# A change to a kernel

A Trainium2 kernel in Tile for eight cores. Each change is traced through the code before it is run; then its result is given, and at the end why.

## The inputs

From the reference program:

~~~python
kernel_name = 'mk_rec_standalone_d1_rec_r8_5ce131'
_drawn_inputs = setup_float32
def setup_float32(seed: int=0):
    np.random.seed(seed)
    _w = jnp.asarray
    def _rec_inputs():
        import jax
        import jax.numpy as jnp
        _rk = jax.random.key(0)
        r_inputs = -0.00171016 + 1.00035 * jax.random.normal(jax.random.fold_in(_rk, 1), (512, 40, 32), jnp.float32)
        return r_inputs
    r_inputs = _rec_inputs()
    def _L0_rec_setup():
        import jax, jax.numpy as jnp
        import numpy as np
        B, F0, K = (256, 40, 32)
        CIN_SIZE = [200, 200]
        def _cin(inputs, params):
            Bb, F0_, Kk = inputs.shape
            res = inputs
            outs = []
            for wq, wk, wv, cw in params:
                x0_wk = inputs * wk
                x0_wv = inputs * wv
                xi_wq = res * wq
                phi = jnp.einsum('bfk,bgk->bkfg', x0_wk, xi_wq)
                alpha = jax.nn.softmax(phi, axis=2)
                x = alpha * jnp.transpose(x0_wv, (0, 2, 1))[:, :, :, None]
                x = x.reshape(Bb, Kk, -1)
                out = jnp.einsum('bkc,cj->bjk', x, cw[0])
                outs.append(out)
                res = out
            cat = jnp.concatenate(outs, axis=1)
            return cat.sum(axis=-1)
        key = jax.random.key(0)
        ks = jax.random.split(key, 1 + 4 * len(CIN_SIZE))
        field_num = [F0] + CIN_SIZE
        d = {'inputs': jax.random.normal(ks[0], (B, F0, K), dtype=jnp.float32)}
        for i in range(len(CIN_SIZE)):
            d[f'wq{i}'] = jax.random.normal(ks[1 + 4 * i], (1, field_num[i], K), dtype=jnp.float32) * 0.05
            d[f'wk{i}'] = jax.random.normal(ks[2 + 4 * i], (1, F0, K), dtype=jnp.float32) * 0.05
            d[f'wv{i}'] = jax.random.normal(ks[3 + 4 * i], (1, F0, K), dtype=jnp.float32) * 0.05
            lim = (6.0 / (F0 * field_num[i] + field_num[i + 1])) ** 0.5
            d[f'cw{i}'] = jax.random.uniform(ks[4 + 4 * i], (1, F0 * field_num[i], field_num[i + 1]), minval=-lim, maxval=lim, dtype=jnp.float32)
        return d
    _L0_rec_all = _L0_rec_setup()
    _L0_rec_in = {k: v for k, v in _L0_rec_all.items() if k in ('wq0', 'wk0', 'wv0', 'cw0', 'wq1', 'wk1', 'wv1', 'cw1')}
    del _L0_rec_all
    return {'r_inputs': r_inputs, 'L0_rec_wq0': _L0_rec_in['wq0'], 'L0_rec_wk0': _L0_rec_in['wk0'], 'L0_rec_wv0': _L0_rec_in['wv0'], 'L0_rec_cw0': _L0_rec_in['cw0'], 'L0_rec_wq1': _L0_rec_in['wq1'], 'L0_rec_wk1': _L0_rec_in['wk1'], 'L0_rec_wv1': _L0_rec_in['wv1'], 'L0_rec_cw1': _L0_rec_in['cw1']}
def setup_float32(seed=0):
    import zlib
    import numpy as np
    out = dict(_drawn_inputs(seed))
    spreads = {}
    factors = {'L0_rec_wq0': 8.0, 'L0_rec_wk0': 8.0, 'L0_rec_wq1': 64.0, 'L0_rec_wk1': 64.0}
    for name, (base, spread) in spreads.items():
        noise = np.random.default_rng([zlib.crc32(name.encode()), seed]).standard_normal(out[name].shape)
        drawn = base * np.exp(spread * noise) if base else spread * noise
        out[name] = jnp.asarray(drawn.astype(out[name].dtype))
    for name, factor in factors.items():
        out[name] = (out[name] * factor).astype(out[name].dtype)
    return out
def setup_inputs():
    return {k: jnp.asarray(v).astype(jnp.bfloat16) for k, v in setup_float32(0).items()}
~~~

## The kernel

This version passes the check below.

~~~python
import numpy as np
import concourse.bass as bass
import concourse.tile as tile
from concourse import mybir
BF = mybir.dt.bfloat16
F32 = mybir.dt.float32
AF = mybir.ActivationFunctionType
OP = mybir.AluOpType
AX = mybir.AxisListType
def input_shard_spec():
    return {"r_inputs": (("core_a", "core_b", "hbm"), None, None)}
def _consts():
    p = np.arange(128)
    kk = np.arange(16)
    c32 = np.arange(32)
    c16 = np.arange(16)
    cols = {}
    cols["I"] = np.eye(128)
    cols["mkk"] = np.repeat((p[:, None] % 16 == kk[None, :]), 10, axis=1)
    cols["mk16"] = (p[:, None] % 16 == kk[None, :])
    cols["m8"] = (np.arange(40)[None, :] % 8 == p[:, None] // 16)
    cols["SA"] = (p[:, None] % 32 == p[None, :] % 32)
    cols["SB"] = (p[:, None] % 8 == p[None, :] % 8)
    cols["SC"] = (p[:, None] % 8 == p[None, :] % 8) & (p[:, None] < 96)
    for u in range(2):
        cols[f"dK{u}"] = (c32[None, :] == u * 16 + p[:, None] % 16)
    for b2 in range(2):
        cols[f"sb{b2}"] = (c16[None, :] == (p[:, None] % 8) * 2 + b2)
    cols["Z"] = np.zeros((128, 32))
    names, arrs, off = {}, [], 0
    for n, a in cols.items():
        names[n] = (off, a.shape[1])
        arrs.append(a.astype(np.float32))
        off += a.shape[1]
    tb = np.concatenate(arrs, axis=1)
    f = {}
    f["mfj"] = (p[:, None] // 32 == np.arange(4)[None, :])
    f["sgn"] = np.where((p[:, None] // 16) % 2 == 1, -1.0, 1.0)
    f["sC"] = (p[:, None] % 32 == c16[None, :])
    fn, fa, off = {}, [], 0
    for n, a in f.items():
        fn[n] = (off, a.shape[1])
        fa.append(a.astype(np.float32))
        off += a.shape[1]
    return names, tb, fn, np.concatenate(fa, axis=1)
def kernel(tc, ins, outs):
    nc = tc.nc
    import contextlib
    import ml_dtypes
    V, S, T, G = nc.vector, nc.scalar, nc.tensor, nc.gpsimd
    Q = nc.sync
    x = ins["r_inputs"]
    out = outs[0]
    cn, ctab, fn, ftab = _consts()
    ctab_d = nc.inline_tensor(ctab.astype(ml_dtypes.bfloat16), name="ctab")
    ftab_d = nc.inline_tensor(ftab, name="ftab")
    def v(t, off, *dims, p0=0, pn=None):
        base = t[:]
        ps, pc = base.ap[0]
        pn = pc - p0 if pn is None else pn
        return bass.AP(base.tensor, base.offset + p0 * ps + off, [[ps, pn]] + [list(q) for q in dims])
    def d(t, off, *dims):
        base = t[:]
        return bass.AP(base.tensor, base.offset + off, [list(q) for q in dims])
    with contextlib.ExitStack() as es:
        P = lambda name, bufs, **kw: es.enter_context(tc.tile_pool(name=name, bufs=bufs, **kw))
        cp = P("cp", 1)
        hp = P("hp", 2)
        qp = P("qp", 2)
        ep = P("ep", 1)
        dp = P("dp", 1, space=bass.MemoryType.DRAM)
        big = P("big", 3, space=bass.MemoryType.PSUM)
        aux = P("aux", 2, space=bass.MemoryType.PSUM)
        S.preload_act_table_set("natural_log_exp_and_others")
        ct = cp.tile([128, ctab.shape[1]], BF, name="ct")
        ft = cp.tile([128, ftab.shape[1]], F32, name="ft")
        xn = cp.tile([80, 32, 32], BF, name="xn")
        wn = cp.tile([80, 5, 32], BF, name="wn")
        wqn = cp.tile([100, 2, 32], BF, name="wqn")
        def C(n, p0=0, pn=128):
            o, w = cn[n]
            return ct[p0:p0 + pn, o:o + w]
        def CB(n, *dims):
            a = C(n)
            return bass.AP(a.tensor, a.offset, [list(a.ap[0])] + [list(q) for q in dims])
        def F(n, j=0, w=1):
            o, _ = fn[n]
            return ft[:, o + j:o + j + w]
        Q.dma_start(out=xn[:, 0:8, :], in_=d(x, 0, [32, 80], [2560, 8], [1, 32]))
        S.dma_start(out=ct[:], in_=ctab_d[:])
        Q.dma_start(out=wn[0:40, 0, :], in_=ins["L0_rec_wk0"][0, :, :])
        S.dma_start(out=ft[:], in_=ftab_d[:])
        Q.dma_start(out=wn[0:40, 1, :], in_=ins["L0_rec_wq0"][0, :, :])
        S.dma_start(out=wn[0:40, 3, :], in_=ins["L0_rec_wk1"][0, :, :])
        for b2 in range(2):
            Q.dma_start(out=wn[b2 * 40:b2 * 40 + 40, 2, :], in_=ins["L0_rec_wv0"][0, :, :])
        S.dma_start(out=wn[0:40, 4, :], in_=ins["L0_rec_wv1"][0, :, :])
        Q.dma_start(out=xn[:, 8:32, :], in_=d(x, 16 * 1280, [32, 80], [2560, 24], [1, 32]))
        S.dma_start(out=wqn[:], in_=d(ins["L0_rec_wq1"], 0, [32, 100], [3200, 2], [1, 32]))
        cw0a = cp.tile([128, 10, 200], BF, name="cw0a")
        cw0b = cp.tile([128, 3, 200], BF, name="cw0b")
        cw1a = cp.tile([128, 50, 200], BF, name="cw1a")
        cw1b = cp.tile([80, 20, 200], BF, name="cw1b")
        vsel = [cp.tile([128, 8, 192], BF, name=f"vsel{i}") for i in range(2)]
        dB = cp.tile([128, 32 * 160], BF, name="dB")
        qba = cp.tile([128, 32, 4, 32], BF, name="qba")
        qbb = cp.tile([128, 32, 4, 8], BF, name="qbb")
        mine = cp.tile([128, 400], BF, name="mine")
        G.memset(cw0b[96:128, :, :], 0.0)
        C0 = (0, 3, 6, 7)
        cw0 = ins["L0_rec_cw0"]
        cw1 = ins["L0_rec_cw1"]
        for fj in range(4):
            G.dma_start(out=v(cw0a, 0, [200, 10], [1, 200], p0=32 * fj, pn=32),
                        in_=d(cw0, fj * 80000, [200, 32], [8000, 10], [1, 200]))
        Bd = dp.tile([8, 40, 200], BF, name="Bd")
        G.dma_start(out=d(Bd, 0, [200, 40], [8000, 8], [1, 200]), in_=d(cw0, 6400, [8000, 40], [200, 8], [1, 200]))
        for c in range(4):
            o, n = (0, 600) if c < 3 else (400, 200)
            G.dma_start(out=v(cw0b, o, [1, n], p0=32 * c, pn=32),
                        in_=d(Bd, C0[c] * 200 + o, [2000, 4], [8000, 8], [1, n]))
        for t in vsel:
            G.memset(t[:], 0.0)
        G.memset(mine[:], 0.0)
        Vd = dp.tile([4, 4, 40, 128], BF, name="Vd")
        Wd = dp.tile([4, 4, 4, 4, 384], BF, name="Wd")
        Qd = [dp.tile([8, 128, 200], BF, name=f"Qd{h}") for h in range(4)]
        Rd = [dp.tile([128, 200], BF, name=f"Rd{q}") for q in range(16)]
        Xd = [dp.tile([16, 64, 200], BF, name=f"Xd{h}") for h in range(4)]
        wt = {}
        def weights0():
            wd = hp.tile([40, 4, 2, 8, 16], BF, name="wd", tag="xd", bufs=1)
            V.tensor_copy(v(wd, 0, [128, 4], [16, 8], [1, 16]), v(wn, 0, [16, 4], [0, 8], [1, 16], pn=40))
            V.tensor_copy(v(wd, 512, [128, 4], [16, 8], [1, 16]), v(wn, 96, [16, 4], [0, 8], [1, 16], pn=40))
            wis = aux.tile([128, 512], F32, name="aux")
            for wi, w in enumerate((0, 2)):
                for i in range(4):
                    kh, b2 = divmod(i, 2)
                    T.matmul(wis[32 * i:32 * i + 32, wi * 40:wi * 40 + 40], lhsT=v(wd, (w * 2 + kh) * 128, [1, 32]),
                             rhs=C("I", 0, 40)[:, 0:40], start=True, stop=True, skip_group_check=True)
            wks = cp.tile([128, 2, 40], F32, name="wks")
            V.tensor_scalar(wks[:], v(wis, 0, [40, 2], [1, 40]), F("sgn"), None, OP.mult)
            wps = aux.tile([128, 512], F32, name="aux")
            for w in (1, 3):
                for kh in range(2):
                    T.matmul(wps[:, (w * 2 + kh) * 40:(w * 2 + kh) * 40 + 40], lhsT=v(wd, (w * 2 + kh) * 128, [1, 128]),
                             rhs=C("I", 0, 40)[:, 0:40], start=True, stop=True)
            wq0s = cp.tile([128, 2, 2, 40], BF, name="wq0s")
            V.tensor_scalar(wq0s[:], v(wps, 80, [40, 2], [0, 2], [1, 40]), F("sgn"), None, OP.mult)
            wv1m = cp.tile([128, 2, 2, 2, 40], BF, name="wv1m")
            for g in range(2):
                V.tensor_tensor(wv1m[:, g], v(wps, 240, [40, 2], [0, 2], [1, 40]), CB("m8", [0, 2], [0, 2], [1, 40]), OP.mult)
            wt.update(wks=wks, wq0s=wq0s, wv1m=wv1m)
        def weights1():
            wqd = hp.tile([100, 2, 2, 16, 8], BF, name="wqd", tag="xd", bufs=1)
            V.tensor_copy(v(wqd, 0, [128, 4], [8, 16], [1, 8]), v(wqn, 0, [16, 4], [1, 16], [0, 8]))
            wqp = aux.tile([128, 512], F32, name="aux")
            for gh in range(2):
                for kh in range(2):
                    T.matmul(wqp[:, kh * 200 + gh * 100:kh * 200 + gh * 100 + 100], lhsT=v(wqd, (gh * 2 + kh) * 128, [1, 128]),
                             rhs=C("I", 0, 100)[:, 0:100], start=True, stop=True)
            wq1r = cp.tile([128, 400], BF, name="wq1r")
            V.tensor_copy(wq1r[:], wqp[:, 0:400])
            wt["wq1r"] = wq1r
        st = {}
        def vload(h0, n):
            for h in range(h0, h0 + n):
                vn = hp.tile([80, 2, 16, 8], BF, name="vn")
                V.tensor_tensor(v(vn, 0, [128, 2], [1, 8], [8, 16]), v(xn, h * 256, [16, 2], [32, 8], [1, 16]),
                                v(wn, 64, [16, 2], [0, 8], [1, 16]), OP.mult)
                Q.dma_start(out=d(Vd, h * 20480, [128, 80], [10240, 2], [1, 128]), in_=vn[:])
            for c in range(4):
                Q.dma_start(out=d(Wd, c * 24576 + h0 * 1536, [384, n * 4], [6144, 4], [1, 384]),
                            in_=d(Vd, h0 * 20480 + C0[c] * 128, [5120, n * 4], [1280, 4], [1, 384]))
        def vread(h):
            vxa = hp.tile([128, 4, 10, 128], BF, name="vxa", bufs=1)
            for i in range(4):
                Q.dma_start(out=v(vxa, i * 1280, [1, 1280]), in_=d(Vd, h * 20480 + i * 5120, [1280, 4], [0, 32], [1, 1280]))
            vxb = hp.tile([128, 4, 384], BF, name="vxb", bufs=1)
            Q.dma_start(out=v(vxb, 0, [1, 1536]), in_=d(Wd, h * 1536, [6144, 16], [0, 8], [1, 1536]))
            st["vx", h] = vxa, vxb
        def prep(h):
            wks, wq0s = wt["wks"], wt["wq0s"]
            xd = hp.tile([80, 8, 2, 8, 16], BF, name="xd", tag="xd", bufs=1)
            V.tensor_copy(v(xd, 0, [128, 16], [16, 8], [1, 16]), v(xn, h * 256, [16, 16], [0, 8], [1, 16]))
            yield
            xi = aux.tile([128, 512], F32, name="aux")
            for g in range(8):
                for i in range(4):
                    kh, b2 = divmod(i, 2)
                    T.matmul(xi[32 * i:32 * i + 32, g * 40:g * 40 + 40], lhsT=v(xd, (g * 2 + kh) * 128, [1, 32]),
                             rhs=C("I", 0, 80)[:, b2 * 40:b2 * 40 + 40], start=True, stop=True, skip_group_check=True)
            xr = hp.tile([128, 32, 40], BF, name="xr", bufs=3)
            q0 = hp.tile([128, 32, 40], BF, name="q0", bufs=1)
            a0s = hp.tile([128, 8, 40], BF, name="a0s", bufs=1)
            a1d = hp.tile([128, 8, 40, 2], BF, name="a1d", bufs=3)
            def amake(l):
                tmp = hp.tile([128, 8, 40], F32, name="atmp", bufs=2)
                V.tensor_tensor(tmp[:], v(xi, 0, [40, 8], [1, 40]), v(wks, l * 40, [0, 8], [1, 40]), OP.mult)
                mx = hp.tile([128, 8], F32, name="amx", bufs=2)
                V.tensor_reduce(mx[:], tmp[:], AX.X, OP.max)
                if l == 0:
                    V.tensor_tensor(a0s[:], tmp[:], v(mx, 0, [1, 8], [0, 40]), OP.subtract)
                else:
                    V.tensor_tensor(a1d[:], v(tmp, 0, [40, 8], [1, 40], [0, 2]), v(mx, 0, [1, 8], [0, 40], [0, 2]), OP.subtract)
            amake(0)
            yield
            for g0, n in ((0, 3), (3, 3), (6, 2)):
                xp = aux.tile([128, 512], F32, name="aux")
                for u in range(n * 4):
                    g, i = divmod(g0 * 4 + u, 4)
                    kh, b2 = divmod(i, 2)
                    T.matmul(xp[:, u * 40:u * 40 + 40], lhsT=v(xd, (g * 2 + kh) * 128, [1, 128]),
                             rhs=C("I", 0, 80)[:, b2 * 40:b2 * 40 + 40], start=True, stop=True)
                S.copy(v(xr, g0 * 160, [1, n * 160]), xp[:, 0:n * 160])
                V.tensor_tensor(v(q0, g0 * 160, [160, n], [1, 160]), v(xr, g0 * 160, [160, n], [1, 160]),
                                v(wq0s, 0, [0, n], [1, 160]), OP.mult)
                if g0 == 0:
                    amake(1)
                yield
            ab = aux.tile([128, 512], F32, name="aux")
            for i in range(4):
                for fj in range(4):
                    T.matmul(ab[32 * fj:32 * fj + 32, i * 80:i * 80 + 80], lhsT=C("I")[:, 32 * i:32 * i + 32],
                             rhs=v(a0s, fj * 10, [40, 8], [1, 10]), start=True, stop=True, skip_group_check=True)
            aB = hp.tile([128, 8, 4, 10], BF, name="aB", bufs=1)
            V.tensor_copy(v(aB, 0, [10, 4], [40, 8], [1, 10]), v(ab, 0, [80, 4], [10, 8], [1, 10]))
            yield
            st["xr", h], st["a1d", h] = xr, a1d
            st["e0", h] = (ep.tile([128, 4, 10, 128], BF, name="e0a", bufs=2), ep.tile([128, 4, 3, 128], BF, name="e0b", bufs=2))
            for hh in range(2):
                V.tensor_tensor(v(dB, hh * 2560, [160, 16], [10, 16], [1, 10]), v(aB, hh * 160, [10, 16], [0, 16], [1, 10]),
                                CB("mkk", [0, 16], [10, 16], [1, 10]), OP.mult)
                for fj in range(4):
                    V.tensor_scalar(v(qba, hh * 2048 + fj * 32, [128, 16], [1, 32]), v(q0, hh * 640, [40, 16], [1, 32]),
                                    F("mfj", fj), 0.0, OP.mult, OP.max)
                for fj in range(4):
                    V.tensor_scalar(v(qbb, hh * 512 + fj * 8, [32, 16], [1, 8]), v(q0, hh * 640 + 32, [40, 16], [1, 8]),
                                    F("mfj", fj), 0.0, OP.mult, OP.max)
                yield
        def l0unit(h, hh, u):
            e0a, e0b = st["e0", h]
            L = big.tile([128, 2, 512], F32, name="big")
            if u < 4:
                i = u
                for j in range(2):
                    for w in range(2):
                        blk = (hh * 4 + j * 2 + w) * 4 + i
                        T.matmul(v(L, j * 512 + w, [32, 10], [2, 16]), lhsT=v(qba, blk * 128, [1, 128]),
                                 rhs=v(dB, blk * 160, [1, 10], [10, 16]), start=True, stop=True, skip_group_check=True)
                S.activation(v(e0a, i * 1280 + hh * 4, [2, 2], [8, 160], [1, 2]), v(L, 0, [512, 2], [2, 160], [1, 2]), AF.Exp)
            else:
                for i in range(4):
                    for g in range(4):
                        blk = (hh * 4 + g) * 4 + i
                        for c in range(4):
                            T.matmul(v(L, i * 256 + g, [64, 3], [4, 16], p0=32 * c, pn=32), lhsT=v(qbb, blk * 32, [1, 32]),
                                     rhs=v(dB, blk * 160 + C0[c], [1, 3], [10, 16]), start=True, stop=True, skip_group_check=True)
                S.activation(v(e0b, hh * 4, [384, 4], [8, 48], [1, 4]), v(L, 0, [256, 4], [4, 48], [1, 4]), AF.Exp)
        def l0rest(h):
            e0a, e0b = st["e0", h]
            vxa, vxb = st["vx", h]
            wq1r = wt["wq1r"]
            r0 = hp.tile([128, 2, 512], BF, name="r0", bufs=1)
            for ty in range(2):
                sp = aux.tile([128, 512], F32, name="aux")
                nf = 10 if ty == 0 else 3
                for f in range(nf):
                    m = C("SA") if ty == 0 else C("SC" if f < 2 else "SB")
                    src = v(e0a, f * 128, [1280, 4], [1, 128]) if ty == 0 else v(e0b, f * 128, [384, 4], [1, 128])
                    T.matmul(sp[:], lhsT=m, rhs=src, start=(f == 0), stop=(f == nf - 1))
                    if f % 4 == 3:
                        yield
                yield
                ls = hp.tile([128, 512], F32, name="ls", bufs=1)
                S.activation(ls[:], sp[:], AF.Ln)
                S.activation(r0[:, ty, :], ls[:], AF.Exp, scale=-1.0)
                yield
            def norm(i):
                V.tensor_tensor(e0a[:, i], e0a[:, i], v(r0, i * 128, [0, 10], [1, 128]), OP.mult)
                V.tensor_tensor(e0a[:, i], e0a[:, i], vxa[:, i], OP.mult)
            norm(0)
            yield
            V.tensor_tensor(e0b[:], e0b[:], v(r0, 512, [128, 4], [0, 3], [1, 128]), OP.mult)
            V.tensor_tensor(e0b[:], e0b[:], v(vxb, 0, [384, 4], [1, 384]), OP.mult)
            yield
            o0 = hp.tile([128, 4, 200], BF, name="o0", bufs=1)
            qs = hp.tile([128, 4, 2, 200], BF, name="qs", bufs=1)
            for i2 in range(2):
                O = aux.tile([128, 512], F32, name="aux")
                for w in range(2):
                    i = i2 * 2 + w
                    if i:
                        norm(i)
                    yield
                    for n in range(13):
                        l, r = (e0a[:, i, n, :], cw0a[:, n, :]) if n < 10 else (e0b[:, i, n - 10, :], cw0b[:, n - 10, :])
                        T.matmul(O[:, w * 200:w * 200 + 200], lhsT=l, rhs=r, start=(n == 0), stop=(n == 12), skip_group_check=True)
                        if n == 6:
                            yield
                    yield
                V.tensor_copy(o0[:, 2 * i2:2 * i2 + 2, :], v(O, 0, [200, 2], [1, 200]))
                qq = hp.tile([128, 2, 200], BF, name="qq", bufs=1)
                V.tensor_tensor(qq[:], o0[:, 2 * i2:2 * i2 + 2, :], v(wq1r, i2 * 200, [0, 2], [1, 200]), OP.mult)
                V.tensor_scalar(v(qs, i2 * 800, [400, 2], [1, 200]), qq[:], 0.0, None, OP.max)
                V.tensor_scalar(v(qs, i2 * 800 + 200, [400, 2], [1, 200]), qq[:], -1.0, 0.0, OP.mult, OP.max)
            Q.dma_start(out=d(Qd[h], 0, [200, 128], [25600, 8], [1, 200]), in_=v(qs, 0, [200, 8], [1, 200]))
            q1 = hp.tile([128, 8, 200], BF, name="q1")
            Q.dma_start(out=v(q1, 0, [1, 1600]), in_=d(Qd[h], 0, [1600, 128], [1, 1600]))
            st["q1", h] = q1
            yield
            pp = aux.tile([128, 512], F32, name="aux")
            for i in range(4):
                T.matmul(pp[32 * h:32 * h + 16, 0:200], lhsT=C(f"sb{i % 2}"), rhs=o0[:, i, :], start=(i == 0), stop=(i == 3))
            V.tensor_copy(mine[32 * h:32 * h + 16, 0:200], pp[32 * h:32 * h + 16, 0:200])
        def l1pre(q):
            h, ql = divmod(q, 4)
            a1d, xr = st["a1d", h], st["xr", h]
            d1 = qp.tile([128, 2, 40, 16], BF, name="d1")
            V.tensor_tensor(v(d1, 0, [16, 80], [2, 8], [1, 2]), v(a1d, ql * 160, [2, 80], [0, 8], [1, 2]),
                            CB("mk16", [0, 80], [2, 8], [1, 2]), OP.mult)
            st["d1", q] = d1
            st["e1", q] = ep.tile([128, 2, 4, 5, 200], BF, name="e1", bufs=3)
        def l1pair(q, n):
            h, ql = divmod(q, 4)
            q1, d1, e1 = st["q1", h], st["d1", q], st["e1", q]
            def lmm(o, g, i, f5):
                T.matmul(o, lhsT=v(d1, g * 640 + f5 * 128, [1, 128], p0=32 * i, pn=32),
                         rhs=v(q1, (ql * 2 + g) * 200, [1, 200], p0=32 * i, pn=32), start=True, stop=True, skip_group_check=True)
            Ls = [big.tile([128, 2, 512], F32, name="big") for _ in range(2)]
            for f in range(2):
                for i in range(4):
                    g, f5 = (n // 2, n % 2 * 2 + f) if n < 4 else (f, 4)
                    lmm(Ls[i // 2][:, i % 2, f * 200:f * 200 + 200], g, i, f5)
            for j in range(2):
                if n < 4:
                    S.activation(v(e1, n // 2 * 4000 + j * 2000 + n % 2 * 400, [1000, 2], [1, 400]),
                                 v(Ls[j], 0, [512, 2], [1, 400]), AF.Exp)
                else:
                    S.activation(v(e1, j * 2000 + 800, [1000, 2], [4000, 2], [1, 200]),
                                 v(Ls[j], 0, [512, 2], [200, 2], [1, 200]), AF.Exp)
        def l1rest(q):
            h, ql = divmod(q, 4)
            e1, xr = st["e1", q], st["xr", h]
            vs = vsel[q % 2]
            sp = aux.tile([128, 512], F32, name="aux")
            for f5 in range(5):
                for b2 in range(2):
                    for t in range(4):
                        T.matmul(sp[32 * t:32 * t + 32, 0:200], lhsT=C(f"dK{b2}"),
                                 rhs=v(e1, (t * 2 + b2) * 1000 + f5 * 200, [1, 200]),
                                 start=(f5 == 0 and b2 == 0), stop=(f5 == 4 and b2 == 1), skip_group_check=True)
                if f5 == 2:
                    yield
            yield
            ls = qp.tile([128, 200], F32, name="ls1")
            S.activation(ls[:], sp[:, 0:200], AF.Ln)
            r1 = qp.tile([128, 200], BF, name="r1")
            S.activation(r1[:], ls[:], AF.Exp, scale=-1.0)
            Q.dma_start(out=d(Rd[q], 0, [200, 8], [1600, 16], [1, 200]), in_=r1[:])
            rr = qp.tile([128, 8, 200], BF, name="rr")
            Q.dma_start(out=v(rr, 0, [1, 1600]), in_=d(Rd[q], 0, [0, 8], [1600, 16], [1, 1600]))
            V.tensor_tensor(v(vs, 0, [192, 8], [40, 5], [1, 8]), v(xr, ql * 320, [40, 8], [8, 5], [1, 8]),
                            v(wt["wv1m"], 0, [40, 8], [8, 5], [1, 8]), OP.mult)
            yield
            yield
            yield
            for t in range(4):
                V.tensor_tensor(v(e1, t * 2000, [1000, 2], [200, 5], [1, 200]), v(e1, t * 2000, [1000, 2], [200, 5], [1, 200]),
                                v(rr, t * 400, [200, 2], [0, 5], [1, 200]), OP.mult)
                yield
            kp = aux.tile([128, 512], F32, name="aux")
            for f5 in range(4):
                for kh in range(2):
                    for b in range(4):
                        blk = b // 2 * 4 + kh * 2 + b % 2
                        T.matmul(kp[32 * b:32 * b + 32, 0:200], lhsT=v(vs, blk * 192 + f5 * 32, [1, 32]),
                                 rhs=v(e1, blk * 1000 + f5 * 200, [1, 200]),
                                 start=(f5 == 0 and kh == 0), stop=(f5 == 3 and kh == 1), skip_group_check=True)
                if f5 == 1:
                    yield
            for kh in range(2):
                for b in range(4):
                    blk = b // 2 * 4 + kh * 2 + b % 2
                    T.matmul(kp[32 * b:32 * b + 32, 200:400], lhsT=v(vs, blk * 192 + 160, [1, 32]),
                             rhs=v(e1, blk * 1000 + 800, [1, 200]),
                             start=(kh == 0), stop=(kh == 1), skip_group_check=True)
            yield
            xs = qp.tile([128, 2, 200], BF, name="xs")
            V.tensor_copy(xs[:], kp[:, 0:400].rearrange("p (a b) -> p a b", a=2))
            for a in range(2):
                Q.dma_start(out=d(Xd[h], ql * 4 * 12800 + a * 6400, [12800, 4], [1, 6400]), in_=xs[:, a, :])
            if ql == 3:
                yield
                yield from fin(h)
        def fin(h):
            xa = hp.tile([128, 16, 50], BF, name="xa", bufs=1)
            xb = hp.tile([80, 16, 20], BF, name="xb", bufs=1)
            Q.dma_start(out=v(xa, 0, [50, 16], [1, 50]), in_=d(Xd[h], 0, [50, 128], [12800, 16], [1, 50]))
            Q.dma_start(out=v(xb, 0, [20, 16], [1, 20]), in_=d(Xd[h], 6400, [20, 80], [12800, 16], [1, 20]))
            yield
            yield
            yield
            fp = aux.tile([128, 512], F32, name="aux")
            for i in range(4):
                T.matmul(fp[32 * i:32 * i + 32, 0:200], lhsT=C("Z"), rhs=cw1a[:, 0, :], start=True, stop=False, skip_group_check=True)
            seq = [[("a", c) for c in range(50) if c % 4 == i] + [("b", c) for c in range(20) if c % 4 == i] for i in range(4)]
            for n in range(max(len(s) for s in seq)):
                for i in range(4):
                    if n >= len(seq[i]):
                        continue
                    ty, c = seq[i][n]
                    if ty == "a":
                        lhsT, rhs = v(xa, c, [50, 16]), cw1a[:, c, :]
                    else:
                        lhsT, rhs = v(xb, c, [20, 16]), cw1b[:, c, :]
                    T.matmul(fp[32 * i:32 * i + 16, 0:200], lhsT=lhsT, rhs=rhs, start=False, stop=(n == len(seq[i]) - 1),
                             skip_group_check=True)
                if n % 5 == 4:
                    yield
            yield
            fs = hp.tile([128, 200], F32, name="fs", bufs=1)
            V.tensor_copy(fs[:], fp[:, 0:200])
            f2 = aux.tile([128, 512], F32, name="aux")
            T.matmul(f2[32 * h:32 * h + 16, 0:200], lhsT=F("sC", 0, 16), rhs=fs[:], start=True, stop=True)
            V.tensor_copy(mine[32 * h:32 * h + 16, 200:400], f2[32 * h:32 * h + 16, 0:200])
        bg = []
        def step(n=1):
            for _ in range(n):
                for g in list(bg):
                    try:
                        next(g)
                    except StopIteration:
                        bg.remove(g)
        def run(g):
            for _ in g:
                pass
        def l0units(h):
            for hh in range(2):
                for u in range(5):
                    yield l0unit(h, hh, u)
        with contextlib.nullcontext():
            weights0()
            run(prep(0))
            for _ in l0units(0):
                pass
            vload(0, 1)
            vread(0)
            weights1()
            r = l0rest(0)
            run(r)
            run(prep(1))
            for _ in l0units(1):
                pass
            vload(1, 3)
            vread(1)
            G.dma_start(out=v(cw1a, 0, [1, 10000]), in_=d(cw1, 0, [10000, 128], [1, 10000]))
            G.dma_start(out=v(cw1b, 0, [1, 4000]), in_=d(cw1, 32 * 40000, [4000, 80], [1, 4000]))
            bg.append(l0rest(1))
            step(8)
            units = []
            for q in range(16):
                l1pre(q)
                for n in range(5):
                    l1pair(q, n)
                    if units:
                        for _ in range(2):
                            if units:
                                l0unit(*units.pop(0))
                        if not units:
                            bg.append(l0rest(st["cur"]))
                    step()
                bg.append(l1rest(q))
                if q in (0, 4):
                    h = 2 + q // 4
                    st["cur"] = h
                    bg.append(prep(h))
                if q in (2, 6):
                    vread(2 + (q - 2) // 4)
                    units = [(2 + (q - 2) // 4, hh, u) for hh in range(2) for u in range(5)]
            step(60)
        every = hp.tile([128, 8, 400], BF, name="every", tag="vxa", bufs=1)
        with tc.collective(replica_groups=[list(range(8))], shared_outs=[every[:]], sems=1) as cc:
            (recv,) = cc.sems
            cc.remote_dma_broadcast_einops(every[:], mine[:], remote_sem=recv, repeat="R p f -> S p R f")
            cc.wait_inc(recv, 16, acquire=[every[:]])
        for h in range(4):
            nc.sync.dma_start(out=d(out, h * 16 * 400, [400, 16], [64 * 400, 8], [1, 400]),
                              in_=v(every, 0, [400, 8], [1, 400], p0=32 * h, pn=16))
~~~

## The check

Each version is built for the chip and then run in the instruction-level simulator with its race detector on. The run must end, and the outputs must be finite and agree with the reference within bounds. A version can fail by a data race, a semaphore race, a deadlock, NaN or inf, wrong values, a read of memory that it has not written, or a refusal by the build. The simulator fills memory that was never written with NaN and refuses most reads of bytes that still belong to an earlier tile. Tile gives a tile its slot at its first write; tiles of one tag take their slots in the order in which the code first writes them, while other ready work may be reordered; a deadlock over slots is found when the kernel is built.

## Change 1, to the kernel above

~~~diff
--- before.py
+++ after.py
@@ -439,7 +439,7 @@
             for hh in range(2):
                 for u in range(5):
                     yield l0unit(h, hh, u)
-        with contextlib.nullcontext():
+        with tc.manual_schedule(engines={mybir.EngineType.PE, mybir.EngineType.Activation}):
             weights0()
             run(prep(0))
             for _ in l0units(0):
~~~

### Trace

1. There is one hunk. `with contextlib.nullcontext():` becomes `with tc.manual_schedule(engines={mybir.EngineType.PE, mybir.EngineType.Activation}):`, around everything from `weights0()` to `step(60)`. No buffer, shape, index or semaphore is altered. What changes is the freedom to reorder PE and Activation work. The tags this touches are the PSUM ones, `aux` (bufs=2) and `big` (bufs=3).

2. Legality. The names used are engine enums. The body of `manual_schedule` is not printed; its name and argument say that these two engines keep the written order, and the rest rests on that reading. Vector, GpSimd and the DMA queues stay reorderable.

3. Space. `aux` tiles are `[128, 512]` F32, which is 2 KiB, one bank each. `big` tiles take two banks, so 3×2 + 2 = 8 banks, the whole PSUM per the Trainium skill's page on PSUM. No spare slot exists.

4. Question: can the written order put a third `aux` first write on PE while both holders still need later PE matmuls? The generators in `bg` are interleaved, so each must be counted by yields.
 - `l0rest`: `sp` is written in resumptions 1–3 and 5. The first `O` is first written in resumption 10 (n = 0..6) and gets its last matmul in 14. It is copied out in 15.
 - `l1rest`: `sp` is written in 1–2 and read by Ln in 3. `kp` is first written in 10 (yield at `if f5 == 1`), finished in 11 and copied out in 12.
 - `prep`: `xi` is written in 2. The `xp` tiles are written in 3, 4 and 5, and `ab` in 6.

5. First trips. `step(8)` takes `l0rest(1)` to resumption 8; q=0 gives 9–13. At q=1, n=1, the first O is copied, `sp` of `l1rest(0)` is live and `xi` starts, so two are held. At n=2 the second `O` starts while `sp` and `xi` are held, a third. `sp` is already fully written, and its Ln on Activation has no unfinished PE work before it, so it frees. Then `xp` of `prep(2)` needs `xi` freed; `amake(1)`, on Vector, is written later but does not depend on `xp`, and Vector may move it. This place closes.

6. Next place: q=4, n=0. `kp` of `l1rest(1)` receives its last matmuls, `sp` of `l0rest(2)` is half done, and `sp` of `l1rest(3)` starts. The `kp` copy `V.tensor_copy(xs[:], ...)` is Vector work on finished data, so a slot frees without a later PE instruction. This also closes.

7. Middle trip: q=5. `units` was filled at the end of q=2 and empties at q=3, n=4, where `bg.append(l0rest(st["cur"]))` precedes that trip's `step()`. Hence `l0rest(2)` does resumption 1 at q=3 n=4, 2–6 in q=4 and 7–11 in q=5. `l1rest(3)`, appended after q=3, does 1–5 in q=4 and 6–10 in q=5. `prep(3)`, appended after q=4, does 1–5 in q=5. The order in `bg` is `l0rest(2)`, `l1rest(3)`, `l1rest(4)`, `prep(3)`.
 - n=2: `sp` of `l1rest(4)` is read; `xi` and the first `xp` are live, and `amake(1)` releases `xi`.
 - n=3: resumption 10 of `l0rest(2)` first writes `O`; `xp` for (3, 3) is written and copied by Activation. `O` remains.
 - n=4: `l0rest(2)` 11 finishes `w=0` only. `l1rest(3)` 10 first writes `kp` with f5 0 and 1. Both slots are held. Then `prep(3)` 5 issues the `xp` matmul for (6, 2).

8. What would free a slot there? `O` needs its `w=1` matmuls, resumptions 13 and 14, at q=6 n=1 and n=2. `kp` needs f5 2, 3 and 4, resumption 11, at q=6 n=0. All are PE instructions written after the blocked `xp` matmul. With PE held in written order they cannot pass it, and it cannot start without a slot. Unlike steps 5 and 6, no Vector or Activation instruction can break this: a copy-out cannot precede the accumulations it reads.

9. Under the original `nullcontext`, the scheduler could bring `kp`'s remaining matmuls forward, free its slot, and then write `xp`. The changed line removes exactly that.

10. Remaining place: `l1pair` takes two `big` tiles and `l0unit` one, all consumed by the Exp written directly after, so `big` does not add a cycle.

11. Weighing: data paths and arithmetic are unchanged, so races or wrong values are unlikely. The cycle at q=5, n=4 does not depend on timing. The forecast is a slot deadlock on `aux`, found when the kernel is built.

Verdict before the run: it deadlocks (chance of passing: 5 in 100).

### Result

The version deadlocked.

~~~text
concourse.bass_interp.DeadlockException: Deadlock detected!
Tile vxb_2562 (needed by I-2563, InstDMACopy from kernel.py::180) is waiting for a slot of tag 'vxb' (without tag= or offset=, a tile's tag is its name) of pool 'hp' (bufs=1); all of that tag's slots are held by vxb_1526.
Tile vxa_2557 (needed by I-2558, InstDMACopy from kernel.py::178) is waiting for a slot of tag 'vxa' (without tag= or offset=, a tile's tag is its name) of pool 'hp' (bufs=1); all of that tag's slots are held by vxa_1521.
Tile e1_1530 (needed by I-1541, InstActivation from kernel.py::337) is waiting for a slot of tag 'e1' (without tag= or offset=, a tile's tag is its name) of pool 'ep' (bufs=3); all of that tag's slots are held by e1_1005, e1_1093, e1_1324.
Tile big_1549 (needed by I-1550, InstMatmult from kernel.py::249) is waiting for a slot of tag 'big' (without tag= or offset=, a tile's tag is its name) of pool 'big' (bufs=3); all of that tag's slots are held by big_1531, big_1532, big_1543.
Tile d1_2052 (needed by I-2053, InstTensorTensor from kernel.py::320) is waiting for a slot of tag 'd1' (without tag= or offset=, a tile's tag is its name) of pool 'qp' (bufs=2); all of that tag's slots are held by d1_1528, d1_1875.
If the tiles on a line above must be live at the same time, raise bufs= for their tag or give some of them another tag.
Core 0, ins I-1542, InstActivation from kernel.py::337 deadlocked waiting for instruction I-1541, InstActivation from kernel.py::337 to start in instruction I-1542
Core 0, ins I-1548, InstActivation from kernel.py::251 deadlocked waiting for instruction I-1542, InstActivation from kernel.py::337 to start in instruction I-1548
Core 0, ins I-1551, InstMatmult from kernel.py::249 deadlocked waiting for instruction I-1550, InstMatmult from kernel.py::249 to start in instruction I-1551
Core 0, ins I-1552, InstMatmult from kernel.py::249 deadlocked waiting for instruction I-1551, InstMatmult from kernel.py::249 to start in instruction I-1552
[cut]
~~~

## Trying a fix

`e1_1530` belongs to q=3; `e1_1005`, `e1_1093`, `e1_1324` are q=0, 1, 2. The `yield` under `if f5 == 1:` splits `kp`: `l1rest(0)` finishes reading `e1_1005` in resumption 11, at q=3, n=0, after both `l0unit` calls. On PE those reads stand behind I-1550, whose `big_1549` needs a slot; `big_1531`, `big_1532`, `big_1543` await Exps from I-1541 on, which needs the `e1` slot. The `manual_schedule` line closes this cycle. A whole `kp` in resumption 10 ends reading one step earlier. It also cures steps 7 and 8 of the trace; a larger `e1` would not. `fin` has the same slip: `fp` spans four resumptions beside the second `O` of `l0rest(2)` when `sp` of `l1rest(6)` starts at q=7, n=0, so its group loses its `yield` too.

~~~diff
--- before.py
+++ after.py
@@ -378,6 +378,4 @@
                                  rhs=v(e1, blk * 1000 + f5 * 200, [1, 200]),
                                  start=(f5 == 0 and kh == 0), stop=(f5 == 3 and kh == 1), skip_group_check=True)
-                if f5 == 1:
-                    yield
             for kh in range(2):
                 for b in range(4):
@@ -417,6 +415,4 @@
                     T.matmul(fp[32 * i:32 * i + 16, 0:200], lhsT=lhsT, rhs=rhs, start=False, stop=(n == len(seq[i]) - 1),
                              skip_group_check=True)
-                if n % 5 == 4:
-                    yield
             yield
             fs = hp.tile([128, 200], F32, name="fs", bufs=1)
~~~

Each `kp` and `fp` is then completed in one resumption, so Vector can empty it before the next `aux` first write. Recounted, no such write meets two tiles that need later PE work; `e1` of q-3 is last read at q-1, n=4. No buffer grows and no arithmetic changes. The remaining risk is a miscount where `prep`, `l0rest` and `l1rest` overlap, or an unseen rule of `manual_schedule`. Passing is likely. Chance of passing: 84 in 100.

The patched version passed the check.

The run confirms that the build finds no deadlock and the values hold; nothing ran on a chip. The patch cures the fault for the check and keeps the written order of both engines. It gives up the interleaving of the `kp` and `fp` groups with the pairs' matmuls. Neither hunk was run alone, so the `fp` cycle rests on the count.

## Why change 1 failed

The rule comes from the code and the message: with PE and Activation in written order, the instruction that releases a slot must not stand behind one which the wait for that slot holds up. For `aux` the same rule asks that at most one of its two tiles still need later PE work when a third is first written. Before the change the scheduler could bring the releasing matmuls forward.

On a chip. The build stops while the instructions are being ordered, so no program exists and nothing reaches a chip.

The trace in hindsight. The forecast of a deadlock was right, but its place was not: step 11 blames `aux` at q=5, n=4, and the build stopped at q=3, n=0. Steps 7 and 8 decided it. Their count holds as a second, later cycle, which the first one hid; no run showed it alone.

Step 10 is false: "`big` does not add a cycle". Its Exps can wait for an `e1` slot, and then `big` is held. No step counted the three `e1` slots. Step 1 shut them out with a false sentence, "The tags this touches are the PSUM ones": `e1` is in SBUF, written by Exps on Activation and read by matmuls on PE, the two engines that were pinned.

Step 7's "order in `bg`" omits `l1rest(2)`, still there for resumptions 11 and 12 at q=5, n=0 and 1. That does not alter its count.

Step 2 read `manual_schedule` from its name; the result supports it.

To carry over. When a change pins engines to written order, check every tag, SBUF as well as PSUM, for a slot whose release needs an instruction that a pinned engine keeps behind the next tile's first write, or behind any other instruction which that write holds up. A last reader that is merely written later, on an engine free to run it, closes no cycle: `amake(1)` in step 5 is one. Count generator resumptions against `bufs`: here three `e1` slots gave ten resumptions and the release came in the eleventh. Go on counting past the first cycle, since it can hide another.
